# A change to a kernel

A Trainium2 kernel in raw Bass. Each change is traced through the code before it is run; then its result is given, and at the end why.

## The inputs

From the reference program:

~~~python
kernel_name = 'mk_gnn_preln_d4_gnn_r32_513a4c'
~~~

The reference program's inputs, by name, type and shape:

~~~text
x: float32 [3125, 128]
src: int32 [53125]
dst: int32 [53125]
edge_attr_128: float32 [53125, 128]
L0_gnn_Wq_w: float32 [128, 128]
L0_gnn_Wq_b: float32 [128]
L0_gnn_Wk_w: float32 [128, 128]
L0_gnn_Wk_b: float32 [128]
L0_gnn_Wv_w: float32 [128, 128]
L0_gnn_Wv_b: float32 [128]
L0_gnn_We_w: float32 [128, 128]
L0_gnn_We_b: float32 [128]
L0_gnn_a_w: float32 [1, 128]
L0_gnn_a_b: float32 [1]
L1_gnn_W: float32 [3, 128, 128]
L1_gnn_a_src: float32 [3, 128]
L1_gnn_a_dst: float32 [3, 128]
L1_gnn_b: float32 [3, 128]
L2_gnn_high_atts: float32 [1, 128]
L2_gnn_diff_atts: float32 [1, 128]
L3_gnn_W1: float32 [3, 128, 128]
L3_gnn_b1: float32 [3, 128]
L3_gnn_gamma: float32 [3, 128]
L3_gnn_beta: float32 [3, 128]
L3_gnn_bn_mean: float32 [3, 128]
L3_gnn_bn_var: float32 [3, 128]
L3_gnn_W2: float32 [3, 128, 128]
L3_gnn_b2: float32 [3, 128]
~~~

## The kernel

This version passes the check below. Parts that the changes do not touch are left out, as marked.

~~~python
import numpy as np
import concourse.bass as bass
from concourse import mybir
from contextlib import ExitStack
fp32 = mybir.dt.float32
bf16 = mybir.dt.bfloat16
fp16 = mybir.dt.float16
i32 = mybir.dt.int32
ALU = mybir.AluOpType
ACT = mybir.ActivationFunctionType
AX = mybir.AxisListType
N = 3125
E = 53125
D = 128
P = 128
# ... lines 16 to 23 left out
ET = E // EP
CT_TILES = 3
SUPER = P * CT_TILES
NSUP = -(-E // SUPER)
TAIL = E - (NSUP - 1) * SUPER
WIN = 32
# ... lines 30 to 37 left out
def build(nc, T, out, stop=99):
    ctx = ExitStack()
    with ctx:
# ... lines 41 to 48 left out
        def sb(scope, name, shape, dt):
            return scope.enter_context(nc.sbuf_tensor(name, shape, dt))
# ... lines 51 to 54 left out
        s_dram = nc.dram_tensor("s_dram", (NSUP * SUPER,), fp32, kind="Internal").ap()
# ... lines 56 to 75 left out
        def layernorm_relu(step, dve, x, h, sq, st, done, last):
            step(nc.vector.tensor_reduce(st[:, 0, :], x[:, :, :], AX.X, ALU.add))
            step(nc.vector.tensor_scalar(st[:, 1, :], st[:, 0, :], 1.0 / D, None, ALU.mult))
            for b0, b1 in HALVES:
                nc.vector.tensor_tensor(h[:, b0:b1, :], x[:, b0:b1, :], st[:, 1, b0:b1].unsqueeze(2).broadcast_to([P, b1 - b0, D]),
# ... lines 81 to 88 left out
            for b0, b1 in HALVES:
                ins = nc.vector.scalar_tensor_tensor(h[:, b0:b1, :], h[:, b0:b1, :], 0.0, st[:, 1, b0:b1].unsqueeze(2).broadcast_to([P, b1 - b0, D]),
# ... lines 91 to 93 left out
        def square_and_root(act, h, sq, st, done):
            for n, (b0, b1) in enumerate(HALVES):
                act.wait_ge(done["centred"], n + 1)
                nc.scalar.activation(sq[:, b0:b1, :], h[:, b0:b1, :], ACT.Square).then_inc(done["squared"], 1)
# ... lines 98 to 101 left out
        def tables(src_i, dst_i, win_i):
            XD = D + 1
            QKV = 3 * D + 2
            with ExitStack() as s:
# ... lines 106 to 123 left out
                full = NSUP - 1
# ... lines 125 to 130 left out
                with nc.Block() as block:
                    @block.sync
                    def _(sp):
# ... lines 134 to 137 left out
                        for b, to in (("L0_gnn_Wq_b", brow[:, 0:D]), ("L0_gnn_Wk_b", brow[:, XD:XD + D]), ("L0_gnn_Wv_b", brow[:, 2 * XD:QKV]), ("L0_gnn_We_b", bias_e[:, :])):
                            sp.dma_start(to, T[b].unsqueeze(0).broadcast_to([P, D])).then_inc(w_in, 16)
                        sp.dma_start(a_row[:, :], T["L0_gnn_a_w"].broadcast_to([P, D])).then_inc(w_in, 16)
                        sp.dma_start(a_col[:, :], T["L0_gnn_a_w"].rearrange("o d -> d o"), allow_slow_non_contiguous=True).then_inc(w_in, 16)
                        sp.dma_start(a_bias[:, :], T["L0_gnn_a_b"].unsqueeze(0).broadcast_to([P, 1])).then_inc(w_in, 16)
                        sp.wait_ge(edge_pad, 2)
                        for name, to in (("src", src_i), ("dst", dst_i)):
# ... lines 145 to 148 left out
                            sp.dma_start(to[rows:rows + 1, full, 0:left], v[m + rows * CT_TILES:E].unsqueeze(0)).then_inc(idx_in, 16)
                        sp.dma_start(win_i[0:1, :], T["dst"][0:full * SUPER + 1:SUPER].unsqueeze(0),
# ... lines 151 to 168 left out
                    def _(act):
# ... lines 170 to 173 left out
                        nc.scalar.activation(wT[:, D:2 * XD:XD], pQ[:, 1, 0:2], ACT.Copy, scale=-SLOPE).then_inc(w_sb, 1)
# ... lines 175 to 180 left out
                    def _(dve):
# ... lines 182 to 190 left out
                        step(nc.vector.tensor_tensor_reduce(out=bias_e[:, :], in0=brow[:, 0:D], in1=a_row[:, :], scale=1.0, scalar=0.0, op0=ALU.mult, op1=ALU.add,
                                                            accum_out=brow[:, D:XD]))
                        step(nc.vector.tensor_tensor_reduce(out=bias_e[:, :], in0=brow[:, XD:XD + D], in1=a_row[:, :], scale=1.0, scalar=a_bias[:, 0:1], op0=ALU.mult,
# ... lines 194 to 196 left out
                        for g in range(NG):
# ... lines 198 to 201 left out
                            nc.vector.tensor_tensor(slots[g % 2], pQ[:, :, 0:QKV], brow[:, :].unsqueeze(1).broadcast_to([P, GB, QKV]), ALU.add).then_inc(q_sb, 1)
# ... lines 203 to 222 left out
        def edges(src_i, dst_i, win_i, flag):
            NT = NSUP * CT_TILES
# ... lines 225 to 228 left out
            NQ = -(-NSUP // QUAD)
# ... lines 230 to 233 left out
            FAR = 1e30
            with ExitStack() as s:
                iota = sb(s, "e_iota", [P, NB * WIN], fp16)
                key = sb(s, "e_key", [P, NSUP, CT_TILES], fp32)
                lo = sb(s, "e_lo", [P, NSUP, CT_TILES], fp32)
                win_p = sb(s, "e_wp", [P, NQ], fp32)
                win_f = sb(s, "e_wf", [P, NQ * QUAD + 1], fp32)
# ... lines 241 to 246 stand in the diff
                linear = sb(s, "e_lin", [P, 2, CT_TILES], fp32)
                q_rows = sb(s, "e_q", [P, RING, CT_TILES, XD], fp32)
                dst_row = sb(s, "e_drow", [P, QW], i32)
                dst_oh = sb(s, "e_doh", [P, 2, CT_TILES, P], fp32)
                masked = sb(s, "e_mask", [P, CT_TILES, P], fp32)
                k_win = sb(s, "e_kwin", [P, 2, XD], fp32)
                weT = sb(s, "e_weT", [P, XD], fp32)
# ... lines 254 to 257 left out
                found = sb(s, "e_found", [P, 2, NB * WIN], bf16)
# ... lines 259 to 262 left out
                dstf = q_rows[:, :, :, :].rearrange("p a t d -> p (a t d)")[:, 0:NT].rearrange("p (s j) -> p s j", s=NSUP)
                tmp = e_in[:, 1, :, :, :].rearrange("p a t d -> p (a t d)")[:, 0:NT].rearrange("p (s j) -> p s j", s=NSUP)
                NR = NQ * QUAD
                line = q_rows[:, :, :, :].rearrange("p a t d -> p (a t d)")[0:1, :]
                row = lambda k, n=1: line[:, k * NR:(k + n) * NR]
                unit = line[:, 12 * NR:12 * NR + 2 * P - WIN]
                value = eT[:, 0, 0:4 * NQ].rearrange("p (t h) -> p t h", t=4)
                win_lo, win_hi = eT[:, 1, 0:NQ], eT[:, 1, NQ:2 * NQ]
                win_int = eT[:, 1, 2 * NQ:3 * NQ].bitcast(i32)
                hi_value = key_oh[:, :, :].rearrange("p t n -> p (t n)").bitcast(fp32)[:, 0:NQ * NB].rearrange("p (h b) -> p h b", h=NQ)
                node_oh = e_in[:, :, :, :, :].rearrange("p a b t d -> p (a b t d)")[:, 0:10 * P].rearrange("p (t h n) -> p t h n", t=2, h=5)
                pC = pb(s, "e_pC", [P, 2048])
# ... lines 275 to 281 stand in the diff
                d_ready = sem("e_d_ready")
                k_ready = [sem(f"e_k_ready{p}") for p in range(2)]
                q_first = [sem(f"e_q_first{p}") for p in range(RING)]
                q_ready = [sem(f"e_q_ready{p}") for p in range(RING)]
                step = Chain("e_dve", nc.vector)
                full = NSUP - 1
                rows = TAIL // CT_TILES
                left = TAIL - rows * CT_TILES
                e_rows = T["edge_attr_128"]
                e_view = e_rows[0:full * SUPER, :].rearrange("(s p j) d -> p s j d", p=P, j=CT_TILES)
                s_view = s_dram[0:NSUP * SUPER].rearrange("(s p j) -> p s j", p=P, j=CT_TILES)
                quad = lambda k: slice(k * WIN, (k + 1) * WIN)
                def groups_of(h):
                    return range(h * QUAD, min((h + 1) * QUAD, NSUP))
# ... lines 296 to 298 left out
                for g in range(NSUP):
# ... lines 300 to 305 left out
                assert len(place) == len(turns) == NSUP + NQ
                def bank(kind, n):
                    return pT[place[kind, n] % 2]
                def wait_bank(pe, kind, n):
                    at = place[kind, n]
                    if at >= 2:
                        what, x = turns[at - 2]
                        pe.wait_ge(S["eT_ready" if what == "T" else "least"], x + 1)
                with nc.Block() as block:
                    @block.sync
                    def _(sp):
                        sp.dma_start(weT[:, 0:D], T["L0_gnn_We_w"]).then_inc(S["w_in"], 16)
                        sp.dma_start(a_row[:, :], T["L0_gnn_a_w"].broadcast_to([P, D])).then_inc(S["w_in"], 16)
# ... lines 319 to 324 left out
                        def load_tail(i):
# ... lines 326 to 329 left out
                            sp.dma_start(e_in[rows:rows + 1, i % 2, 0, 0:left, :], e_rows[m + rows * CT_TILES:E, :].unsqueeze(0)
                                         ).then_inc(e_ready[i % 2], 16)
                        def load_quad(h):
                            if h:
                                sp.wait_ge(S["doh_ready"], h)
                            for k, g in enumerate(groups_of(h)):
                                n = min(SUPER, E - g * SUPER)
                                sp.dma_start(dst_row[quad(k), 0:n], T["dst"][g * SUPER:g * SUPER + n].unsqueeze(0).broadcast_to([WIN, n])).then_inc(d_ready, 16)
                            if h >= 2:
                                sp.wait_ge(S["mm_done"], (h - 1) * QUAD)
# ... lines 340 to 347 left out
                        for i in range(2, NSUP // 2 + 1):
                            if i < NSUP // 2:
# ... lines 350 to 354 left out
                        with sp.If(sp.value_load(flag[0:1, 0:1], min_val=0, max_val=1) > 0):
                            sp.wait_ge(S["wide"], NQ)
                            sp.dma_start(s_view, scores[:, 0:NT].rearrange("p (s j) -> p s j", j=CT_TILES)).then_inc(S["out"], 16)
                            sp.wait_ge(S["out"], 16)
                            sp.dma_start(scores[0:EP, :], s_dram[0:E].rearrange("(p j) -> p j", p=EP)).then_inc(S["back"], 16)
                            sp.wait_ge(S["back"], 16)
                    @block.gpsimd
                    def _(pool):
                        nc.gpsimd.memset(ones_row[:, :], 1.0).then_inc(S["const"], 1)
                        nc.gpsimd.iota(part[:, :], pattern=[[1, 1]], base=0, channel_multiplier=1,
                                       allow_small_or_imprecise_dtypes=True).then_inc(S["const"], 1)
                        nc.gpsimd.iota(iota[:, :], pattern=[[1, NB * WIN]], base=0, channel_multiplier=0,
# ... lines 367 to 384 left out
                        with pool.If(general > 0):
                            for g in range(NSUP):
                                if g >= RING:
                                    pool.wait_ge(S["added"], g - RING + 1)
# ... lines 389 to 391 left out
                        with pool.If(general < 1):
                            for g in range(NSUP):
                                if g >= RING:
                                    pool.wait_ge(S["added"], g - RING + 1)
                                gather(g, q_table, src_i, q_ready, ALU.bypass)
                    @block.scalar
                    def _(act):
                        act.wait_ge(S["we_tr"], 1)
                        act.wait_ge(S["w_col"], 1)
                        nc.scalar.activation(weT[:, 0:D], pT[0][:, 0:D], ACT.Copy).then_inc(S["we_sb"], 1)
                        nc.scalar.activation(weT[:, D:XD], pT[1][:, 0:1], ACT.Copy, scale=-SLOPE).then_inc(S["we_sb"], 1)
                        def turned(g):
                            act.wait_ge(S["tr_done"], g + 1)
# ... lines 405 to 410 stand in the diff
                            nc.scalar.activation(v, v, ACT.Exp, scale=-1.0, bias=nmz[:, 0, h:h + 1], accum_out=nmz[:, 1, h:h + 1]).then_inc(S["expo"], 1)
                        def copy_found(g):
                            act.wait_ge(S["oh_used"], CT_TILES * (g + 1))
                            if g >= 2:
                                act.wait_ge(S["stored"], g - 1)
                            for a, (b0, b1) in enumerate(HB):
                                o = (g % 2) * 1024 + a * 512
                                ins = nc.scalar.activation(found[:, g % 2, b0 * WIN:b1 * WIN], pC[:, o:o + (b1 - b0) * WIN], ACT.Copy)
                            ins.then_inc(S["found"], 1)
                        def relu(g):
                            act.wait_ge(S["added"], g + 1)
                            if g >= 2:
                                act.wait_ge(S["dot_done"], g - 1)
                            v = pZ[g % 2][:, 0:XW].rearrange("p (j d) -> p j d", j=CT_TILES)
# ... lines 425 to 433 stand in the diff
                            if g >= 8 and g % QUAD == 0:
                                exponentials(g // QUAD - 2)
                        exponentials(NQ - 1)
                        with act.If(act.value_load(flag[0:1, 0:1], min_val=0, max_val=1) < 1):
                            act.wait_ge(S["row_a"], 1)
                            nc.scalar.activation(row(8, 4), row(8, 4), ACT.Exp).then_inc(S["row_e"], 1)
                    @block.vector
                    def _(dve):
                        nc.vector.memset(win_f[:, NSUP:NQ * QUAD + 1], -4.0 * NP)
                        step(nc.vector.tensor_copy(win_f[0:1, 0:NSUP], win_i[0:1, :]))
                        step(nc.vector.tensor_scalar(win_f[0:1, 0:NSUP], win_f[0:1, 0:NSUP], float(NP - WIN), None, ALU.min))
                        nc.vector.tensor_copy(win_i[0:1, :], win_f[0:1, 0:NSUP]).then_inc(S["prep"], 1)
# ... lines 446 to 448 left out
                        step(nc.vector.tensor_copy(lo[:, :, :], tmp.bitcast(i32)))
                        step(nc.vector.tensor_copy(key[:, :, :], src_i[:, :, :]))
                        step(nc.vector.tensor_tensor(key[:, :, :], key[:, :, :], lo[:, :, :], ALU.subtract))
# ... lines 452 to 458 left out
                        for k in range(QUAD):
                            ins = nc.vector.tensor_tensor(is_last[quad(k), :], win_p[quad(k), :], win_f[quad(k), k + 1:NQ * QUAD + 1:QUAD], ALU.is_equal)
                        step(ins)
                        step(nc.vector.tensor_scalar(small[:, 2:3], part[:, :], 0.0, None, ALU.not_equal))
                        step(nc.vector.tensor_scalar(keep[:, :], is_last[:, :], 0.0, small[:, 2:3], ALU.is_equal, ALU.mult))
                        step(nc.vector.tensor_tensor(tmp, dstf, win_f[:, 0:NSUP].unsqueeze(2).broadcast_to([P, NSUP, CT_TILES]), ALU.subtract))
                        step(nc.vector.tensor_tensor(key[:, :, :], key[:, :, :], tmp, ALU.add))
                        good = eT[:, :, :].rearrange("p a n -> p (a n)")[:, 0:NT].rearrange("p (s j) -> p s j", s=NSUP)
# ... lines 467 to 479 left out
                        nc.vector.scalar_tensor_tensor(win_p[:, :], flag[:, 0:1].broadcast_to([P, NQ]), -2.0 * NP, win_p[:, :],
# ... lines 481 to 483 left out
                        step(nc.vector.tensor_scalar(a_row[:, :], a_row[:, :], SLOPE - 1.0, None, ALU.mult))
                        def make_dst_oh(h):
                            dve.wait_ge(d_ready, 16 * min((h + 1) * QUAD, NSUP))
                            if h >= 2:
                                dve.wait_ge(S["mm_done"], (h - 1) * QUAD)
                            if h == NQ - 1:
                                nc.vector.memset(dst_row[quad(NSUP - 1 - h * QUAD), TAIL:QW], -1).then_inc(S["tail"], 1)
# ... lines 491 to 501 stand in the diff
                                dve.wait_ge(S["oh_used"], n - KS + 1)
                            nc.vector.tensor_scalar(key_oh[:, n % KS, :], iota[:, :], key[:, g, k:k + 1], None, ALU.is_equal).then_inc(S["key_ready"], 1)
                        def store(g):
                            at = dve.value_load(win_i[0:1, g:g + 1], min_val=0, max_val=NP - WIN)
                            dve.wait_ge(S["found"], g + 1)
                            if g:
                                dve.wait_ge(S["stored"], g)
                            v = counts[:, :, bass.ds(at, WIN)]
                            nc.vector.tensor_tensor(v, v, found[:, g % 2, :].rearrange("p (b w) -> p b w", w=WIN), ALU.add).then_inc(S["stored"], 1)
                        def dots(g):
                            dve.wait_ge(S["relu"], g + 1)
                            for k in range(CT_TILES):
                                v = z[:, g % 2, k, :]
                                ins = nc.vector.tensor_tensor_reduce(out=v, in0=v, in1=a_row[:, :], scale=1.0, scalar=linear[:, g % 2, k:k + 1], op0=ALU.mult, op1=ALU.add,
                                                                     accum_out=scores[:, g * CT_TILES + k:g * CT_TILES + k + 1])
                            ins.then_inc(S["dot_done"], 1)
                        def widen(h):
                            dve.wait_ge(S["dot_done"], min((h + 1) * QUAD, NSUP))
                            if h:
                                dve.wait_ge(S["expo"], h)
                            v = scores[:, h * QUAD * CT_TILES:(h + 1) * QUAD * CT_TILES].rearrange("p (k j) -> p j k", k=QUAD)
                            nc.vector.tensor_copy(masked[:, :, :].rearrange("p j (k w) -> p j k w", k=QUAD),
                                                  v.unsqueeze(3).broadcast_to([P, CT_TILES, QUAD, WIN])).then_inc(S["wide"], 1)
                        def least(h):
                            dve.wait_ge(S["doh_ready"], h + 1)
                            dve.wait_ge(S["spread"], h + 1)
                            v = masked[:, :, :].rearrange("p j q -> p (j q)")
                            nc.vector.tensor_scalar(masked[:, :, :], dst_oh[:, h % 2, :, :], 1.0, -FAR, ALU.subtract, ALU.mult).then_inc(S["penalty"], 1)
                            dve.wait_ge(S["penalty"], h + 1)
                            nc.vector.tensor_tensor_reduce(out=v, in0=v, in1=bank("B", h)[:, 0:QW], scale=1.0, scalar=4 * FAR, op0=ALU.add, op1=ALU.min,
                                                           accum_out=nmz[:, 0, h:h + 1]).then_inc(S["least"], 1)
# ... lines 533 to 539 stand in the diff
                                store(g - 1)
                            if g < NSUP:
                                make_key(g, 2)
                            if LAG <= g:
                                dots(g - LAG)
                            if (g - LAG) % QUAD == QUAD - 1 and g > LAG:
                                widen((g - LAG) // QUAD)
                            if g >= 7 and g % QUAD == 3:
                                least(g // QUAD - 1)
# ... lines 549 to 551 left out
                        least(NQ - 1)
                        with dve.If(dve.value_load(flag[0:1, 0:1], min_val=0, max_val=1) > 0):
                            dve.wait_ge(S["back"], 16)
                            nc.vector.tensor_scalar(scores[0:EP, :], scores[0:EP, :], -1.0, None, ALU.mult)
                        with dve.If(dve.value_load(flag[0:1, 0:1], min_val=0, max_val=1) < 1):
                            end = Chain("e_end", nc.vector)
                            nm, zz = nmz[:, 0, :], nmz[:, 1, :]
                            dve.wait_ge(S["expo"], NQ)
                            end(nc.vector.scalar_tensor_tensor(zz, nm, 0.1 * FAR, zz, ALU.is_lt, ALU.mult))
                            nc.vector.tensor_tensor(value[:, 0:2, :], nmz[:, :, :], is_last[:, :].unsqueeze(1).broadcast_to([P, 2, NQ]), ALU.mult).then_inc(S["ends"], 1)
# ... lines 562 to 572 left out
                            end(nc.vector.tensor_scalar(row(1), step_row, 0.0, None, ALU.is_equal))
# ... lines 574 to 603 left out
                            end(nc.vector.tensor_scalar(row(1), row(1), 0.0, None, ALU.is_equal))
# ... lines 605 to 608 left out
                            end(nc.vector.tensor_tensor(hi_value, win_hi.unsqueeze(2).broadcast_to([P, NQ, NB]), iota[:, 0:NB].unsqueeze(1).broadcast_to([P, NQ, NB]),
                                                        ALU.is_equal))
                            nc.vector.tensor_tensor(hi_value, hi_value, value[:, 3, :].unsqueeze(2).broadcast_to([P, NQ, NB]), ALU.mult).then_inc(S["hi"], 1)
                            for n in range(NQ // 5):
                                if n >= 2:
                                    dve.wait_ge(S["node_mm"], n - 1)
                                nc.vector.tensor_tensor(node_oh[:, n % 2, :, :], iota[:, 0:P].unsqueeze(1).broadcast_to([P, 5, P]),
                                                        win_lo[:, n * 5:n * 5 + 5].unsqueeze(2).broadcast_to([P, 5, P]), ALU.is_equal).then_inc(S["node_oh"], 1)
# ... lines 617 to 619 left out
                    def _(pe):
# ... lines 621 to 624 left out
                        nc.tensor.matmul(pT[1][:, 0:1], weT[:, 0:D], a_col[:, :], start=True, stop=True).then_inc(S["w_col"], 1)
# ... lines 626 to 632 left out
                        def add_rows(g):
                            pe.wait_ge(q_ready[g % RING], (g // RING + 1) * 16 * CT_TILES)
                            nc.tensor.matmul(pZ[g % 2][:, 0:XW], ident[:, :], q_rows[:, g % RING, :, :].rearrange("p t d -> p (t d)"), start=False, stop=True,
                                             skip_group_check=True).then_inc(S["added"], 1)
                        def spread(h):
                            wait_bank(pe, "B", h)
                            pe.wait_ge(S["wide"], h + 1)
                            for j in range(CT_TILES):
                                ins = nc.tensor.matmul(bank("B", h)[:, j * P:(j + 1) * P], masked[:, j, :], ident[:, :], start=True, stop=True)
                            ins.then_inc(S["spread"], 1)
                        for kind, g in turns:
                            if kind == "B":
                                spread(g)
# ... lines 646 to 652 left out
                            pe.wait_ge(S["lo_ready"], g + 1)
                            if g >= 2:
                                pe.wait_ge(S["found"], g - 1)
                            for k in range(CT_TILES):
                                n = g * CT_TILES + k
                                pe.wait_ge(S["key_ready"], n + 1)
                                for a, (b0, b1) in enumerate(HB):
                                    o = (g % 2) * 1024 + a * 512
                                    ins = nc.tensor.matmul(pC[:, o:o + (b1 - b0) * WIN], lo_oh[:, g % 2, k, :], key_oh[:, n % KS, b0 * WIN:b1 * WIN],
                                                           start=(k == 0), stop=(k == CT_TILES - 1), skip_group_check=True)
                                ins.then_inc(S["oh_used"], 1)
                            pe.wait_ge(S["eT_ready"], g + 1)
                            pe.wait_ge(S["doh_ready"], g // QUAD + 1)
                            if g % QUAD == 0:
                                pe.wait_ge(k_ready[g // QUAD % 2], quad_loads(g // QUAD))
                            if g >= 2:
                                pe.wait_ge(S["relu"], g - 1)
# ... lines 670 to 675 left out
                            ins.then_inc(S["mm_done"], 1)
                            if g:
                                add_rows(g - 1)
                            if g == NSUP - 1:
# ... lines 680 to 701 left out
                general_counts(flag, iota, key, lo, src_i, dst_i, q_rows, e_in, dst_oh, key_oh, lo_oh, small, pC, HB)
        def general_counts(flag, iota, key, lo, src_i, dst_i, z, e_in, zeros, key_oh, lo_oh, small, pC, HB):
            NT = NSUP * CT_TILES
            hi, dstf = (z[:, k:k + 2, :, :].rearrange("p a t d -> p (a t d)")[:, 0:NT] for k in (0, 2))
            rel, good = (e_in[:, k, :, :, :].rearrange("p a t d -> p (a t d)")[:, 0:NT] for k in (0, 1))
            keys, los, srcs, dsts = (t[:, :, :].rearrange("p s j -> p (s j)") for t in (key, lo, src_i, dst_i))
            start = small[:, 2:3]
            zero = zeros[:, 0, :, :].rearrange("p j q -> p (j q)").bitcast(bf16)
            S = {n: sem(f"c_{n}") for n in ("made", "used", "zeroed", "stored", "own")}
# ... lines 711 to 713 left out
            with nc.Block() as block:
                @block.vector
                def _(dve):
                    with dve.If(dve.value_load(flag[0:1, 0:1], min_val=0, max_val=1) > 0):
# ... lines 718 to 728 left out
                        with dve.Fori(0, NP // GWIN) as w:
# ... lines 730 to 740 left out
                            with dve.Fori(0, GROUPS) as t:
                                dve.wait_ge(S["used"], w * GROUPS + t + 1)
                                for n in range(SLOTS):
                                    nc.vector.tensor_scalar(lo_oh[:, 0, n, :], iota[:, 0:P], los[:, bass.ds(t * SLOTS + n, 1)], None, ALU.is_equal)
                                    ins = nc.vector.tensor_scalar(key_oh[:, n, 0:NB * GWIN], iota[:, 0:NB * GWIN], keys[:, bass.ds(t * SLOTS + n, 1)], None, ALU.is_equal)
# ... lines 746 to 750 left out
                            ins.then_inc(S["stored"], 1)
                @block.tensor
                def _(pe):
                    with pe.If(pe.value_load(flag[0:1, 0:1], min_val=0, max_val=1) > 0):
                        pe.wait_ge(S["zeroed"], 1)
                        pe.sem_inc(S["stored"], 1)
                        with pe.Fori(0, NP // GWIN) as w:
                            pe.wait_ge(S["stored"], w + 1)
# ... lines 759 to 761 left out
                            with pe.Fori(0, GROUPS) as t:
                                pe.wait_ge(S["made"], w * GROUPS + t + 1)
                                for n in range(SLOTS):
                                    for a, (b0, b1) in enumerate(HB):
                                        ins = nc.tensor.matmul(pC[:, a * 512:a * 512 + (b1 - b0) * GWIN], lo_oh[:, 0, n, :],
                                                               key_oh[:, n, b0 * GWIN:b1 * GWIN], start=False, stop=True, skip_group_check=True)
                                ins.then_inc(S["used"], 1)
        def edge_softmax(hN, flag):
            HC = 25
            LS = 5
            with ExitStack() as s:
# ... lines 773 to 782 left out
                lo = sb(s, "s_lo", [P, ET], fp32)
                hi = sb(s, "s_hi", [P, ET], fp32)
                iota = sb(s, "s_iota", [P, P], fp16)
                iota25 = sb(s, "s_iota25", [P, NB], fp32)
                alpha = sb(s, "s_alpha", [P, 3, ET], bf16)
                lo_oh = sb(s, "s_lo_oh", [P, 2, LS, P], bf16)
# ... lines 789 to 798 left out
                hi_ready, lo_ready, hist = sem("s_hi_ready"), sem("s_lo_ready"), sem("s_hist")
# ... lines 800 to 802 left out
                with nc.Block() as block:
                    @block.sync
                    def _(sp):
                        with sp.If(sp.value_load(flag[0:1, 0:1], min_val=0, max_val=1) > 0):
                            sp.wait_ge(pad, 1)
                            sp.dma_start(dst_i[0:EP, 1:ET + 1], T["dst"].rearrange("(p j) -> p j", p=EP)).then_inc(idx_in, 16)
                            sp.dma_start(dst_i[1:EP, 0:1], T["dst"][ET - 1:E - ET:ET].unsqueeze(1), allow_slow_non_contiguous=True).then_inc(idx_in, 16)
                            sp.dma_start(dst_i[0:EP - 1, ET + 1:ET + 2], T["dst"][ET:E:ET].unsqueeze(1), allow_slow_non_contiguous=True).then_inc(idx_in, 16)
                    @block.gpsimd
                    def _(pool):
                        with pool.If(pool.value_load(flag[0:1, 0:1], min_val=0, max_val=1) > 0):
                            nc.gpsimd.iota(iota[:, :], pattern=[[1, P]], base=0, channel_multiplier=0,
                                           allow_small_or_imprecise_dtypes=True).then_inc(const, 1)
                            nc.gpsimd.iota(iota25[:, :], pattern=[[1, NB]], base=0, channel_multiplier=0,
                                           allow_small_or_imprecise_dtypes=True).then_inc(const, 1)
                            def weigh(i, par):
                                v = slice(0, EP)
                                pool.wait_ge(own, i + 1)
                                for k in range(3):
                                    ins = nc.gpsimd.tensor_tensor(hi_al[v, par, :, k, :], hi_oh[v, par, :, :],
                                                                  alpha[v, k, bass.ds(i * HC, HC)].unsqueeze(2).broadcast_to([EP, HC, NB]), ALU.mult)
# ... lines 824 to 830 left out
                    def _(dve):
                        with dve.If(dve.value_load(flag[0:1, 0:1], min_val=0, max_val=1) > 0):
# ... lines 833 to 837 left out
                            step(nc.vector.tensor_tensor(link[v, :], dstF[v, 0:ET + 1], dstF[v, 1:ET + 2], ALU.is_equal))
# ... lines 839 to 842 left out
                            for n, (back, kind) in enumerate(passes):
                                o = bwd if back else fwd
                                data = val[v, 0:ET]
                                gate = (pen if kind == "max" else link)[v, 1:ET + 1] if back else (pen if kind == "max" else link)[v, 0:ET]
                                dest = o[v, :]
                                if back:
# ... lines 849 to 852 left out
                                step(nc.vector.tensor_copy(col[v, 0:1], o[v, 0:1] if back else o[v, ET - 1:ET]))
# ... lines 854 to 864 left out
                                nc.vector.tensor_copy(rowc[0:1, 1, v], rowc[0:1, 0, 1:EP + 1] if back else rowc[0:1, 0, 0:EP]).then_inc(rc_ready, 1)
# ... lines 866 to 885 left out
                            def make_hi(i, par):
                                nc.vector.tensor_tensor(hi_oh[v, par, :, :], hi[v, bass.ds(i * HC, HC)].unsqueeze(2).broadcast_to([EP, HC, NB]),
                                                        iota25[v, :].unsqueeze(1).broadcast_to([EP, HC, NB]), ALU.is_equal).then_inc(own, 1)
                            def make_lo(i, u0):
                                for u in range(HC // LS):
                                    dve.wait_ge(hist, i * (HC // LS) + u + 1)
                                    for j in range(u * LS, (u + 1) * LS):
                                        ins = nc.vector.tensor_scalar(lo_oh[v, (u0 + u) % 2, j % LS, :], iota[v, :], lo[v, bass.ds(i * HC + j, 1)], None, ALU.is_equal)
                                    ins.then_inc(lo_ready, 1)
# ... lines 895 to 913 left out
                    def _(pe):
                        with pe.If(pe.value_load(flag[0:1, 0:1], min_val=0, max_val=1) > 0):
# ... lines 916 to 924 left out
                            def products(i, par):
                                for j in range(HC):
                                    if j == 0:
                                        pe.wait_ge(hi_ready, i + 1)
                                    if j % LS == 0:
                                        pe.wait_ge(lo_ready, i * (HC // LS) + j // LS + 1)
# ... lines 931 to 1011 left out
        def gat_layers(hbuf):
# ... lines 1013 to 1015 left out
            with ExitStack() as s:
# ... lines 1017 to 1044 left out
                def load_weights(sp, layer, w_in):
                    sp.dma_start(w_ext[:, 0:D], T["L1_gnn_W"][layer, :, :]).then_inc(w_in, 16)
                    sp.dma_start(a_col[:, 0:1], T["L1_gnn_a_src"][layer, :].unsqueeze(1)).then_inc(w_in, 16)
                    sp.dma_start(a_col[:, 1:2], T["L1_gnn_a_dst"][layer, :].unsqueeze(1)).then_inc(w_in, 16)
# ... lines 1049 to 1070 left out
                def turn_act(act, S, n):
                    act.wait_ge(S["tr"], n + 1)
                    nc.scalar.activation(hT[:, :], pL[:, 0:CHUNK], ACT.Relu).then_inc(S["tr_sb"], 1)
# ... lines 1074 to 1112 left out
        def gat(layer, last, val, nxt, rows_of, wide_of, work, hT, wT, a_col, w_ext, b_row, ones, al, al2, ap, amax, m, R, rng, flag, z, rz,
# ... lines 1114 to 1116 left out
            rows, wide = rows_of(nxt), wide_of(nxt)
# ... lines 1118 to 1132 left out
            with nc.Block() as block:
                @block.sync
                def _(sp):
                    sp.dma_start(b_row[:, :], T["L1_gnn_b"][layer, :].unsqueeze(0).broadcast_to([P, D])).then_inc(S["b_in"], 16)
# ... lines 1137 to 1139 left out
                def _(pool):
                    pool.wait_ge(S["flag"], 1)
                    with one_if(pool):
                        if not last:
                            nc.gpsimd.memset(wide[:, :, D:WD], 1.0).then_inc(S["ones"], 1)
                            pool.wait_ge(S["ones"], 1)
                @block.scalar
                def _(act):
# ... lines 1148 to 1156 left out
                    with one_if(act):
                        act.wait_ge(S["args"], 1)
                        nc.scalar.activation(rho[:, 0:NB], rho[:, 0:NB], ACT.Exp).then_inc(S["exps"], 1)
                        nc.scalar.activation(B[:, :], al[:, 0, :], ACT.Exp, scale=SLOPE).then_inc(S["exps"], 1)
                        nc.scalar.activation(C[:, :], al[:, 0, :], ACT.Exp, scale=1.0 - SLOPE).then_inc(S["exps"], 1)
                        act.wait_ge(S["exps"], 3)
                        def scale_values(b0, b1):
                            for b in range(b0, b1):
                                nc.scalar.activation(val[:, b, :], val[:, b, :], ACT.Copy, scale=B[:, b:b + 1]).then_inc(S["scaled"], 1)
                        def copy_rho(c):
                            act.wait_ge(S["spread"], c + 1)
# ... lines 1168 to 1183 left out
                def _(dve):
# ... lines 1185 to 1192 left out
                    with one_if(dve):
# ... lines 1194 to 1197 left out
                        def make_diag(c):
                            if c >= 2 and not last:
                                dve.wait_ge(S["tr"], c - 1)
                            nc.vector.tensor_tensor(diag, ident[:, :].unsqueeze(1).broadcast_to([P, GB, P]),
                                                    rho[:, c * GB:(c + 1) * GB].unsqueeze(2).broadcast_to([P, GB, P]), ALU.mult).then_inc(S["diag"], 1)
# ... lines 1203 to 1210 left out
                        def normalise(c):
# ... lines 1212 to 1222 left out
                            if not last and c + 1 < NG:
                                dve.wait_ge(S["spread"], c + 2)
# ... lines 1225 to 1228 left out
                        def relu(c):
# ... lines 1230 to 1234 left out
                        for c in range(NG):
                            for b in range(NB):
                                weights(c, b)
                                if b == 0 and c == 0:
                                    dve.wait_ge(S["spread"], 1)
# ... lines 1240 to 1250 left out
                def _(pe):
                    logit_range_pe(pe, rng, ones, S, pR)
                    pe.wait_ge(S["flag"], 1)
                    with general_if(pe):
# ... lines 1255 to 1257 left out
                        if not last:
                            pe.wait_ge(G["relu"], NG)
# ... lines 1260 to 1262 left out
                    with one_if(pe):
                        def spread(c):
# ... lines 1265 to 1270 left out
                            ins.then_inc(S["spread"], 1)
# ... lines 1272 to 1305 left out
        def own_shift_weights(tag, S, F, val, hN, work, al, al2, ap, amax, m, R, rng, z, rz, b_row, ones, ps):
# ... lines 1307 to 1312 left out
            def scalar(act):
                def exponentials(c, par):
                    for b in range(NB):
# ... lines 1316 to 1321 left out
                        nc.scalar.activation(e2[:, b % 2, :], pR[:, par, CHUNK:2 * CHUNK], ACT.Exp, bias=al2[:, b:b + 1]).then_inc(S["e_ready"], 1)
# ... lines 1323 to 1326 left out
            def vector(dve, step):
# ... lines 1328 to 1372 left out
                def relu(c):
                    v = hN[:, bass.ds((c - 1) * GB, GB), :]
                    nc.vector.tensor_scalar(v, v, 0.0, None, ALU.max).then_inc(S["relu"], 1)
# ... lines 1376 to 1394 left out
            def tensor(pe):
# ... lines 1396 to 1402 left out
                def spread(c, par):
# ... lines 1404 to 1429 left out
        def local_attention(hN):
            tag = "l2"
            WD = D + 1
            with ExitStack() as s:
# ... lines 1434 to 1456 left out
                with nc.Block() as block:
                    @block.sync
                    def _(sp):
                        sp.dma_start(w_row[:, 0, :], T["L2_gnn_high_atts"].broadcast_to([P, D])).then_inc(S["w_in"], 16)
                        sp.dma_start(w_row[:, 1, :], T["L2_gnn_diff_atts"].broadcast_to([P, D])).then_inc(S["w_in"], 16)
# ... lines 1462 to 1484 left out
        def one_shift(hN, tag, val, parts, turn, fin, al, A, rng, flag, pTurn, pO):
# ... lines 1486 to 1489 left out
            with nc.Block() as block:
# ... lines 1491 to 1512 left out
                def _(dve):
                    with dve.If(dve.value_load(flag[0:1, 0:1], min_val=0, max_val=1) < 1):
# ... lines 1515 to 1517 left out
                        for g in range(NG):
                            v = val[:, g * GB:(g + 1) * GB, :]
                            nc.vector.tensor_tensor(v, v, A[:, g * GB:(g + 1) * GB].unsqueeze(2).broadcast_to([P, GB, WD]), ALU.mult).then_inc(S["left"], 1)
# ... lines 1521 to 1573 left out
        def own_shifts(hN, tag, val, acc, e2, ones, al, ap, amax, rng, flag, pA, pB, pC, pO):
# ... lines 1575 to 1580 left out
            with nc.Block() as block:
                @block.scalar
                def _(act):
                    with act.If(act.value_load(flag[0:1, 0:1], min_val=0, max_val=1) > 0):
                        act.sem_inc(S["e_ready"], 1)
                        act.sem_inc(S["tanh"], 1)
                        with act.Fori(0, NG) as c:
                            for b in range(NB):
# ... lines 1589 to 1592 left out
                                nc.scalar.activation(e1[:, b % SLOTS, :], pA[:, 0:CHUNK], ACT.Exp, bias=al[:, b:b + 1]).then_inc(S["e_ready"], 1)
# ... lines 1594 to 1596 left out
                def _(dve):
                    with dve.If(dve.value_load(flag[0:1, 0:1], min_val=0, max_val=1) > 0):
# ... lines 1599 to 1619 left out
                        with dve.Fori(0, NG) as c:
                            nc.vector.tensor_tensor(diag, ident[:, :].unsqueeze(1).broadcast_to([P, GB, P]),
                                                    amax[:, bass.ds(c * GB, GB)].unsqueeze(2).broadcast_to([P, GB, P]), ALU.mult).then_inc(S["diag_ready"], 1)
# ... lines 1623 to 1629 left out
                            for k0, k1 in ((0, 3), (3, GB)):
                                o = pO[:, bank_of(k0, D + 1):bank_of(k0, D + 1) + (k1 - k0) * (D + 1)].rearrange("p (b w) -> p b w", w=D + 1)
                                nc.vector.tensor_scalar(z[:, k0:k1].unsqueeze(2), o[:, :, D:D + 1], TINY, None, ALU.max).then_inc(S["acc_m"], 1)
# ... lines 1633 to 1678 left out
        def gin(hN):
# ... lines 1680 to 1683 left out
            with ExitStack() as s:
# ... lines 1685 to 1705 left out
                with nc.Block() as block:
# ... lines 1707 to 1761 left out
                    def _(act):
# ... lines 1763 to 1765 left out
                        for l in range(L):
                            for c in range(NG):
# ... lines 1768 to 1771 left out
                                nc.scalar.activation(t1[:, :].rearrange("p (h n) -> p h n", h=2), halves(pM), ACT.Relu, bias=cols[:, BETA][:, l:l + 1],
                                                     scale=cols[:, GAMMA][:, l:l + 1]).then_inc(S["m1_act"], 1)
                                act.wait_ge(S["m2"], n + 1)
                                nc.scalar.activation(t1[:, :].rearrange("p (h n) -> p h n", h=2), halves(pM), ACT.Relu,
                                                     bias=cols[:, B2][:, l:l + 1]).then_inc(S["h_new"], 1)
# ... lines 1777 to 1853 left out
~~~

## The check

Each version is built for the chip and then run in the instruction-level simulator with its race detector on. The run must end, and the outputs must be finite and agree with the reference within bounds. A version can fail by a data race, a semaphore race, a deadlock, NaN or inf, wrong values, a read of memory that it has not written, or a refusal by the build. The simulator fills memory that was never written with NaN and refuses most reads of bytes that still belong to an earlier tile.

## Change 1, to the kernel above

~~~diff
--- before.py
+++ after.py
@@ -241,6 +241,7 @@
                 part = sb(s, "e_part", [P, 1], fp32)
                 key_oh = sb(s, "e_koh", [P, KS, NB * WIN], bf16)
                 lo_oh = sb(s, "e_loh", [P, 2, CT_TILES, P], bf16)
+                far = sb(s, "e_far", [P, CT_TILES, P], bf16)
                 e_in = sb(s, "e_e", [P, 2, 2, CT_TILES, D], fp32)
                 eT = sb(s, "e_eT", [P, 2, QW], fp32)
                 z = sb(s, "e_z", [P, 2, CT_TILES, D], fp32)
@@ -275,7 +276,7 @@
                 pT = [pb(s, f"e_pT{q}", [P, 512]) for q in range(2)]
                 pZ = [pb(s, f"e_pZ{q}", [P, 512]) for q in range(2)]
                 names = ("w_in", "const", "we_tr", "we_sb", "prep", "win_r", "win_b", "fl_t", "fl_r", "fl_b", "tr_done", "eT_ready", "lo_ready",
-                         "key_ready", "oh_used", "doh_ready", "found", "stored", "mm_done", "added", "relu", "dot_done", "wide", "spread", "least", "expo", "w_col", "out", "back",
+                         "far", "key_ready", "oh_used", "doh_ready", "found", "stored", "mm_done", "added", "relu", "dot_done", "wide", "spread", "least", "expo", "w_col", "out", "back",
                          "tail", "penalty", "ends", "row_a", "row_e", "row_z", "put", "node_oh", "node_mm", "hi")
                 S = {n: sem(f"e_{n}") for n in names}
                 e_ready = [sem(f"e_in_ready{p}") for p in range(2)]
@@ -405,6 +406,16 @@
                             if g >= 2:
                                 act.wait_ge(S["mm_done"], g - 1)
                             nc.scalar.activation(eT[:, g % 2, :], bank("T", g)[:, 0:QW], ACT.Copy).then_inc(S["eT_ready"], 1)
+                        def make_lo(g):
+                            if g >= 2:
+                                act.wait_ge(S["oh_used"], CT_TILES * (g - 1))
+                            if g:
+                                act.wait_ge(S["lo_ready"], g)
+                            for k in range(CT_TILES):
+                                ins = nc.scalar.activation(far[:, k, :], iota[:, 0:P], ACT.Square, scale=-1.0, bias=lo[:, g, k:k + 1])
+                            ins.then_inc(S["far"], 1)
+                            act.wait_ge(S["far"], g + 1)
+                            nc.scalar.activation(lo_oh[:, g % 2, :, :], far[:, :, :], ACT.Relu, scale=-1.0, bias=1.0).then_inc(S["lo_ready"], 1)
                         def exponentials(h):
                             act.wait_ge(S["least"], h + 1)
                             v = masked[:, :, :].rearrange("p j q -> p (j q)")
@@ -425,9 +436,12 @@
                             nc.scalar.activation(linear[:, g % 2, :].unsqueeze(2), v[:, :, D:XD], ACT.Copy)
                             nc.scalar.activation(z[:, g % 2, :, :], v[:, :, 0:D], ACT.Relu).then_inc(S["relu"], 1)
                         act.wait_ge(S["prep"], 2)
+                        make_lo(0)
                         for g in range(NSUP + LAG):
                             if g < NSUP:
                                 turned(g)
+                            if g + 1 < NSUP:
+                                make_lo(g + 1)
                                 copy_found(g)
                             if 1 <= g <= NSUP:
                                 relu(g - 1)
@@ -491,11 +505,6 @@
                                 dve.wait_ge(S["tail"], 1)
                             nc.vector.tensor_scalar(dst_oh[:, h % 2, :, :].rearrange("p j q -> p q j"), dst_row[:, :].rearrange("p (q j) -> p q j", j=CT_TILES),
                                                     win_p[:, h:h + 1], None, ALU.is_equal).then_inc(S["doh_ready"], 1)
-                        def make_lo(g):
-                            if g >= 2:
-                                dve.wait_ge(S["oh_used"], CT_TILES * (g - 1))
-                            nc.vector.tensor_tensor(lo_oh[:, g % 2, :, :], iota[:, 0:P].unsqueeze(1).broadcast_to([P, CT_TILES, P]),
-                                                    lo[:, g, :].unsqueeze(2).broadcast_to([P, CT_TILES, P]), ALU.is_equal).then_inc(S["lo_ready"], 1)
                         def make_key(g, k):
                             n = g * CT_TILES + k
                             if n >= KS:
@@ -533,7 +542,6 @@
                         make_dst_oh(0)
                         for g in range(NSUP + LAG):
                             if g < NSUP:
-                                make_lo(g)
                                 make_key(g, 0)
                                 make_key(g, 1)
                             if 1 <= g <= NSUP:
~~~

### Trace

1. The diff, hunk by hunk.
- Hunk 1 adds SBUF buffer `far`, `[P, CT_TILES, P]` bf16.
- Hunk 2 adds the name `"far"` to the list, giving one more semaphore, `S["far"]`.
- Hunk 3 adds a scalar-queue `make_lo(g)`: three Square activations into `far`, a wait, then one Relu into `lo_oh[:, g % 2]` with an increment of `lo_ready`.
- Hunk 4 adds `make_lo(0)` before the scalar loop and puts `if g + 1 < NSUP: make_lo(g + 1)` between `turned(g)` and `copy_found(g)`.
- Hunk 5 deletes the vector `make_lo`, with its wait on `oh_used`.
- Hunk 6 deletes its call in the vector loop.

2. Constants. `SUPER` = 128 * 3 = 384. 53125 / 384 is about 138.35, so `NSUP` = 139 and the groups are 0 to 138. `far` takes 3 * 128 * 2 = 768 bytes per partition. The SBUF total cannot be formed from the printed lines, and the growth is small.

3. Does the new arithmetic give the one-hot? The first activation computes Square(-iota + lo), which is d * d for integer d. The second computes Relu(1 - d * d). For d = 0 this is 1, for |d| = 1 it is 0, and for larger |d| it is negative before Relu, hence 0. bf16 holds 0 and 1 exactly, and rounding a large square cannot bring it near 1. `iota[:, 0:P]` is fp16 with values up to 127, which are exact. The values match the removed `is_equal`.

4. Are the operands legal? `bias=lo[:, g, k:k + 1]` is a `[P, 1]` fp32 pointer in SBUF, and the Trainium skill's ScalarE page allows a `[128,1]` pointer bias and an immediate scale and bias. The input, `far` and `lo_oh` are all in SBUF. `far[:, :, :]` and `lo_oh[:, g % 2, :, :]` both have shape [128, 3, 128]. Legality closes here as far as the page goes.

5. Who writes `lo` and `iota` before the first scalar read? `lo` comes from the vector `tensor_copy(lo[:, :, :], tmp.bitcast(i32))`, and `iota` from the gpsimd iota. `make_lo(0)` stands after `act.wait_ge(S["prep"], 2)`. One increment of `prep` is printed, before `lo` is built; the second is on a line left out. That same wait already guards the scalar writes to `eT`, whose bytes the vector preamble uses as `good` after `lo` is computed. The exact place stays unseen, and no fault is shown.

6. Reuse of `far` on one queue. `make_lo(g)` with g >= 1 first waits `S["lo_ready"]` >= g, which is met when the Relu of g - 1 has completed and finished reading `far`. The third Square increments `S["far"]`, and `act.wait_ge(S["far"], g + 1)` holds the Relu. The first two Squares carry no increment of their own, but the Trainium skill's PSUM page calls the ScalarE queue strict FIFO and says updates fire on instruction completion. Nothing in the printed lines singles this out as a race.

7. Reuse of `lo_oh`. For g = 2 the wait is `oh_used` >= 3, the three products of group 0. For g = 138 it is `oh_used` >= 411, products 0 to 410, ending with group 136, which used the same slot 0. The tensor side waits `S["lo_ready"], g + 1` before reading. The wait that left with the vector block has its replacement here.

8. Does the new order make a cycle in early or middle trips? At g = 0 the scalar queue does `turned(0)`, `make_lo(1)` with `lo_ready` >= 1 already on its way, and then `copy_found(0)`, which waits `oh_used` >= 3. The products of group 0 need `lo_ready` >= 1 and keys 0 to 2, all independent of `found`. At g = 70, `make_lo(71)` waits `oh_used` >= 210, the groups through 69. Group 69's products wait `found` >= 68, supplied by `copy_found(67)`, which was issued three trips earlier. `turned(70)` comes before `make_lo(71)`, so the scalar queue does not withhold the transpose copy. No cycle arises there.

9. What does the last trip do? The context line `copy_found(g)` keeps its indentation, but the line above it is now governed by `if g + 1 < NSUP:`. Previously it stood under `if g < NSUP:`. At g = 137, 138 < 139 holds, so `make_lo(138)` and `copy_found(137)` are issued. At g = 138, 139 < 139 is false: `turned(138)` runs and `copy_found(138)` is never emitted. Later trips have still larger g.

10. Who needs that copy? The increment is `ins.then_inc(S["found"], 1)`, once per call, for g = 0 to 137, so `S["found"]` ends at 138. The vector loop runs `for g in range(NSUP + LAG)`, with `if 1 <= g <= NSUP:` guarding `store(g - 1)`. `relu(g - 1)` under the same bounds and the lag in `dots` require `LAG` of at least 1, so g = 139 is reached and calls `store(138)`.

11. Inside `store(138)` stands `dve.wait_ge(S["found"], g + 1)`, that is `found` >= 139. The printed lines contain no other increment of `S["found"]`. The tensor engine's `pe.wait_ge(S["found"], g - 1)` asks at most 137 and passes. The vector queue stops at 138 < 139, so the remaining dots, `widen`, `least(NQ - 1)` and the `least` increment that `exponentials(NQ - 1)` awaits never come. The scalar queue stops as well.

12. Weighing. The missing final `copy_found` is certain on every schedule and every input, since the loop is unrolled in Python. The left-out second `prep` increment leaves only a possible race on `lo` or `iota`, which the ordering of the `eT` scratch makes unlikely. The values themselves are sound. The forecast is that the run stalls with the vector engine waiting for the 139th `found`.

Verdict before the run: it deadlocks (chance of passing: 3 in 100).

### Result

The version deadlocked.

~~~text
DeadlockException: Deadlock detected!
simulate(): machine quiescent with 21 timeline(s) still parked — deadlock:
  The program has branches, so an instruction said to be still to come may never run.
  Core 0: DVE is stuck at I-13485 (EventSemaphore, just before kernel.py:519): e_found (Sem117) is 138 and must be >= 139. Everything found on this core that adds to it has run; ACT I-9413 (Activation, kernel.py:429) is the last in program order.
  Core 0: ACT is stuck at I-9430 (Activation, kernel.py:422): e_least (Sem125) is 33 and must be >= 34. DVE I-36869 (ISA, kernel.py:540) would add 1, but comes 12 instructions after I-13485, where DVE is stuck; 1 more instruction would add to it.
  Core 0: PE is stuck at I-17537 (Matmult, kernel.py:649): e_wide (Sem123) is 34 and must be >= 35. DVE I-13506 (Tenso
~~~

## Trying a fix

Steps 9 to 11 found this fault: `copy_found(138)` is never emitted because the call stands under `if g + 1 < NSUP:`. The message's `e_found` of 138 against 139 is `store(138)`; ACT at `e_least` 33 and PE at `e_wide` 34 wait behind DVE. The call needs its own `if g < NSUP:`.

~~~diff
--- before.py
+++ after.py
@@ -443,4 +443,5 @@
                             if g + 1 < NSUP:
                                 make_lo(g + 1)
+                            if g < NSUP:
                                 copy_found(g)
                             if 1 <= g <= NSUP:
~~~

Trip 138 now emits `copy_found(138)`, so `found` reaches 139 and `store(138)` can run; `make_lo` still stops at group 138. The copy waits for `oh_used` of 417, supplied by the last products, whose own wait asks `found` of 137 and whose last key stands behind `store(137)`, which asks `found` of 138, supplied by `copy_found(137)`. The first run reached the final groups without a reported race. What remains is the final numerical comparison and the later phases, which that run never reached; neither gives a specific cause for doubt. Chance of passing: 91 in 100.

The patched version passed the check.

The run confirms that the single guard ends the stall: all 139 copies are issued, and the final comparison and later phases pass. The patch cures the fault and adds no wait beyond those inside `copy_found(138)`, which the kernel had before the change. It gives up nothing of the change, as `make_lo` stays on the scalar queue and still stops at group 138. No other printed call fell under the narrower guard. The patched version was not run on a chip.

## Why change 1 failed

The rule that decides the case is that a wait for at least a count needs increments in the emitted program that add up to that count. It comes from the code and the message. Before the change, `if g < NSUP:` covered both `turned(g)` and `copy_found(g)`, so each group's `store` had its copy. On a chip (not run) the same wait could never be met; the Trainium skill's page on debugging hangs lists unsatisfiable semaphore waits among the causes of hangs.

The trace in hindsight. The forecast of the trace was right. Step 9 decided it by reading which `if` now governs `copy_found(g)`, and steps 10 and 11 counted the increments against the last wait. The counts in steps 2 and 7 hold. Step 5 left open the second `prep` increment, on a left-out line, and step 12 called a race there unlikely. The patched version keeps these reads of `lo` and `iota` unchanged, so its pass settles that doubt and the reuse of `far` in step 6 for the simulator, not for the chip. Step 8's finding of no earlier cycle agrees with the message, whose counts are those of the last group and the last quads.

To carry over. When a guarded call is inserted above an existing line inside a Python `if`, check which guard the old line now falls under, and count its semaphore increments on the last trip against the final wait.
